# A change to a kernel

A Trainium2 kernel in raw Bass. Each change is traced through the code before it is run; then its result is given, and at the end why.

## The inputs

From the reference program:

~~~python
kernel_name = 'mk_audio_tower_d2_tok_audfeat256_r4_16f496'
~~~

The reference program's inputs, by name, type and shape:

~~~text
x: float32 [64, 375, 16]
L0_tok_W: float32 [64, 256]
L0_tok_b: float32 [64]
L0_tok_gamma: float32 [64]
L0_tok_beta: float32 [64]
L0_attn_Wq: float32 [64, 64]
L0_attn_bq: float32 [64]
L0_attn_Wk: float32 [64, 64]
L0_attn_bk: float32 [64]
L0_attn_Wv: float32 [64, 64]
L0_attn_bv: float32 [64]
L0_attn_Wl: float32 [64, 64]
L0_attn_bl: float32 [64]
L0_attn_gamma: float32 [64]
L0_attn_beta: float32 [64]
L0_ffn_router_w: float32 [32, 64]
L0_ffn_router_b: float32 [32]
L0_ffn_W1: float32 [32, 64, 16]
L0_ffn_b1: float32 [32, 16]
L0_ffn_W2: float32 [32, 16, 64]
L0_ffn_b2: float32 [32, 64]
L1_attn_kw1: float32 [64, 64]
L1_attn_kb1: float32 [64]
L1_attn_kw2: float32 [32, 64]
L1_attn_kb2: float32 [32]
L1_attn_qw1: float32 [64, 64]
L1_attn_qb1: float32 [64]
L1_attn_qw2: float32 [32, 64]
L1_attn_qb2: float32 [32]
L1_attn_vw: float32 [64, 64]
L1_attn_vb: float32 [64]
L1_ffn_sW1: float32 [64, 64]
L1_ffn_sb1: float32 [64]
L1_ffn_sW2: float32 [64, 128]
L1_ffn_sb2: float32 [128]
L1_ffn_sW3: float32 [128, 64]
L1_ffn_sb3: float32 [64]
L1_ffn_eW1: float32 [4, 64, 128]
L1_ffn_eb1: float32 [4, 128]
L1_ffn_eW2: float32 [4, 128, 64]
L1_ffn_eb2: float32 [4, 64]
L1_ffn_eW3: float32 [4, 64, 64]
L1_ffn_eb3: float32 [4, 64]
L1_ffn_gW: float32 [64, 4]
L1_ffn_gb: float32 [4]
~~~

## The kernel

This version passes the check below. Parts that the changes do not touch are left out, as marked.

~~~python
from contextlib import ExitStack
import numpy as np
import concourse.bass as bass
from concourse import mybir
B, SEQ, FEAT = 64, 375, 16
PATCH, STRIDE, D = 16, 8, 64
TOK = (SEQ - PATCH) // STRIDE + 1
BLOCKS = TOK + PATCH // STRIDE - 1
P = 128
HALVES = P // D
HB = B // HALVES
CHUNKS = 4
CB = HB // CHUNKS
CW = CB * TOK
PADW = CW + D - TOK
CJ = CB // 2
TT = 60
NT = CW // (2 * TT)
NE, NH = 32, 16
MT = NE * NH // P
KP = 32
SH1, SH2, EH1, EH2, EX = 64, 128, 128, 64, 4
BANKS = 8
BIG = 2.0 ** 100
EPS = 1e-5
PI = float(np.float32(np.pi))
F32 = mybir.dt.float32
F32R = mybir.dt.float32r
BF16 = mybir.dt.bfloat16
ALU = mybir.AluOpType
ACT = mybir.ActivationFunctionType
LN_EXP = "natural_log_exp_and_others"
AX = mybir.AxisListType
PACK = [
    ("tokW", P), ("center", P), ("tokb", 1), ("tokg", 1), ("tokbeta", 1),
    ("mean", P), ("Wq", P), ("Wk", P), ("Wv", P), ("Wl", P), ("bq", 1), ("bk", 1), ("bv", 1), ("bl", 1),
    ("bng", 1), ("bnb", 1), ("avg", P), ("ident", P),
    ("router", HALVES * NE), ("routerb", HALVES * NE), ("rank", HALVES * NE),
    ("W1", MT * P), ("M1", MT * P), ("W2", MT * D), ("B2", HALVES * P),
    ("kw1", P), ("qw1", P), ("kw2", P), ("qw2", P), ("vw", P), ("vb", CB * D), ("causal", TOK),
    ("kb1", 1), ("qb1", 1), ("kb2", 1), ("qb2", 1), ("fold", 1), ("sbias", 1),
    ("gW", HALVES * EX), ("gb", HALVES * EX), ("grank", HALVES * EX),
    ("sW1", P), ("sW2", HALVES * P), ("sW3", D), ("eW1", EX * P), ("eW2", EX * D),
    ("eW3", 2 * D), ("eB3", P), ("gsel", HALVES * 2 * P),
    ("sb1", 1), ("sb2", 1), ("sb3", 1), ("eb1", EX), ("eb2", 2),
]
COL, WIDTH = {}, dict(PACK)
_at = 0
for _n, _w in PACK:
    COL[_n] = _at
    _at += _w
PACKW = _at
CUT1 = COL["mean"]
CUT2 = COL["router"]
HID_ACT, HID_DVE = (0, 1, 3, 5, 6), (2, 4, 7)
GT_AT, GATES_IN = 3, ((), (0, 1), (2,), (3,))
E1_ACT = ((0, 1, 3, 4, 5, 7), (0, 2, 4, 6), (0, 2, 4, 6), (0, 2, 4, 6))
RELU_ACT = 2
LG_BEHIND, LG_AT = 3, 1
BN_AFTER = 1
OH_AT = 4
AHEAD = 2
def live(c):
    return 0 <= c < CHUNKS
def psum_plan():
    plan, uses, drains, release, count = {}, [0] * BANKS, [0] * BANKS, [0] * BANKS, 0
    readers = {"k": 2}
    def fill(tile, hold=8):
        nonlocal count
        b = release.index(min(release))
        after = drains[b] + readers.get(tile[0], 1)
        plan[tile] = (b, uses[b], drains[b], after)
        uses[b] += 1
        drains[b] = after
        release[b] = count + hold
        count += 1
    fill("setup", 1)
    for s in range(CHUNKS + 9):
        for tile, behind, hold in (("tok", 0, 12), ("var0", 1, 4), ("cen1", 2, 12), ("var1", 3, 4), ("q", 4, 4),
                                   ("k", 4, 5), ("s", 5, 7), ("v", 5, 5), ("pta", 7, 5), ("ptb", 7, 5),
                                   ("pv", 8, 5), ("wl", 9, 5)):
            if live(s - behind):
                fill((tile, s - behind), hold)
    for c in range(CHUNKS):
        if c == BN_AFTER:
            fill("bn1", 4)
        fill(("cen2", c), 12)
    for s in range(CHUNKS + 4):
        for tile, behind, hold in (("lg", LG_BEHIND, 7), ("var2", 1, 3)):
            if live(s - behind) and (tile, s - behind) != ("lg", CHUNKS - 1):
                fill((tile, s - behind), hold)
    for c in range(CHUNKS + 6):
        if live(c):
            for i in range(HALVES * MT):
                if c == 0 and i == 0:
                    fill(("oh", 0, 0), 4), fill(("oh", 0, 1), 4)
                fill(("hid", c, i))
                if c == 0 and i == max(LG_AT, AHEAD - 1):
                    fill(("lg", CHUNKS - 1), 7)
                if i == OH_AT and live(c + 1):
                    fill(("oh", c + 1, 0), 6), fill(("oh", c + 1, 1), 6)
        if live(c - 1):
            fill(("moe", c - 1), 6)
        if live(c - 2):
            fill(("cen3", c - 2), 16)
        if live(c - 3):
            fill(("var3", c - 3), 4)
        if live(c - 6):
            fill(("q1", c - 6), 6)
        if live(c - 5):
            fill(("k1", c - 5), 6)
        if c == 7:
            fill(("v3", 0), 5)
    for c in range(CHUNKS):
        fill(("k2", c)), fill(("q2", c))
    for c in range(1, CHUNKS):
        fill(("v3", c), 5)
    for s in range(CHUNKS + 4):
        for tile, behind, hold in (("st", 0, 4), ("ret", 1, 4), ("cen4", 2, 9), ("var4", 3, 3), ("s1", 4, 4)):
            if tile == "s1" and s == 4:
                fill("gate", 12)
            if live(s - behind):
                fill((tile, s - behind), hold)
    for c in range(CHUNKS):
        fill(("s2a", c)), fill(("s2b", c))
    for c in range(CHUNKS + 1):
        if live(c):
            for i in range(HALVES * EX):
                fill(("e1", c, i))
                if i == GT_AT:
                    for g in GATES_IN[c]:
                        fill(("gt", g), 8)
        if c:
            for i in (0, 2):
                fill(("e2", c - 1, i)), fill(("e2", c - 1, i + 1)), fill(("g", c - 1, i)), fill(("g", c - 1, i + 1))
            fill(("fin", c - 1))
    return plan
def audio_tower_kernel(nc, xblk, wpack, out):
    plan = psum_plan()
    each = range(CHUNKS)
    with ExitStack() as ctx:
        def sb(name, *free, dt=F32):
            return ctx.enter_context(nc.sbuf_tensor(name, [P, *free], dt))
        def sem(name):
            return ctx.enter_context(nc.semaphore(name))
        bank = [ctx.enter_context(nc.psum_tensor(f"bank{i}", [P, 512], F32)) for i in range(BANKS)]
        filled = [sem(f"filled{i}") for i in range(BANKS)]
        drained = [sem(f"drained{i}") for i in range(BANKS)]
        GT = CHUNKS * NT * HALVES
        W = sb("W", PACKW)
        X = sb("X", CHUNKS, HALVES, CB, BLOCKS)
        tokW = sb("tokW_centred", 2 * D + 1)
        eps = sb("eps", 1)
        sq = sb("sq", CHUNKS, CW)
        lnv = sb("lnv", CHUNKS, CW)
        rstd = sb("rstd", CHUNKS, CW)
        z = sb("z", CHUNKS, CW)
        h0 = sb("h0", CHUNKS, CW)
        x1 = sb("x1", CHUNKS, PADW)
        q = sb("q", CHUNKS, PADW)
        diag = sb("diag", CHUNKS, CB, HALVES, TOK)
        v = sb("v", CHUNKS, CJ, HALVES, D)
        mx = sb("mx", CHUNKS, CB)
        e = sb("e", CHUNKS, PADW)
        rsum = sb("rsum", CHUNKS, CB)
        rinv = sb("rinv", CHUNKS, CB)
        pT = sb("pT", CHUNKS, CB, 2, TOK)
        stats = sb("stats", CHUNKS, 6)
        bn = sb("bn", 12)
        h01 = sb("h01", CHUNKS, CW)
        x2 = sb("x2", CHUNKS, PADW)
        lmx = sb("lmx", CHUNKS, NT * HALVES)
        first = sb("first", CHUNKS, NT * HALVES, NE)
        onehot = sb("onehot", 2, NT, HALVES, 2, NE, dt=BF16)
        xs = sb("xs", 2, HALVES, CHUNKS, CW, dt=F32R)
        ident_b = sb("ident_b", P, dt=BF16)
        ident_r = sb("ident_r", P, dt=F32R)
        w1s = sb("w1s", 2, MT, P, dt=F32R)
        e1s = sb("e1s", 2, EX, P, dt=F32R)
        center_r = sb("center_r", P, dt=F32R)
        b2s = sb("b2s", HALVES, P, dt=F32R)
        b3s = sb("b3s", P, dt=F32R)
        gsel = sb("gsel", 4, P, dt=F32R)
        hid = sb("hid", 2, HALVES * MT, CW)
        gl = sb("gl", GT, EX)
        ga = sb("ga", GT, EX)
# ... lines 187 to 205 left out
        def w(name, lo=0, n=None, rows=slice(0, P)):
            n = WIDTH[name] if n is None else n
            return W[rows, COL[name] + lo:COL[name] + lo + n]
# ... lines 209 to 211 left out
        CONSTANTS = 9
# ... lines 213 to 229 left out
        def ps(tile, rows=slice(0, P), n=CW):
            return bank[plan[tile][0]][rows, 0:n]
        def claim(pe, tile):
            b, use, before, _ = plan[tile]
            if use:
                pe.wait_ge(drained[b], before)
        def full(tile):
            return filled[plan[tile][0]]
        def arrived(eng, tile):
            b, use, _, _ = plan[tile]
            eng.wait_ge(filled[b], use + 1)
        def free(tile):
            return drained[plan[tile][0]]
        def evacuated(eng, tile):
            b, _, _, after = plan[tile]
            eng.wait_ge(drained[b], after)
        def y_wait(eng, c):
            eng.wait_ge(*((y_ready, c + 1) if c < RELU_ACT else (y2_ready, c - RELU_ACT + 1)))
# ... lines 248 to 250 left out
        def _(sp):
# ... lines 252 to 256 left out
            for r in range(2):
                for c in each:
                    n = CHUNKS * r + c
                    if r:
                        arrived(sp, ("hid", c, HALVES * MT - 1))
                    for part, src, ready, count in ((0, xh, xh_ready, n + 1), (1, xl, xl_ready[c], r + 1)):
                        sp.wait_ge(ready, count)
# ... lines 264 to 273 left out
        def _(pe):
            mm = nc.tensor.matmul
            def centre(i, src, c):
                t = (f"cen{i}", c)
                claim(pe, t)
                mm(ps(t), w("center"), src[:, c, 0:CW], start=True, stop=True).then_inc(full(t), 1)
            def centre_parts(i, c):
                t = (f"cen{i}", c)
                pe.wait_ge(weights_split, SPLITS)
                pe.wait_ge(hlo_ready, c + 1)
                claim(pe, t)
                mm(ps(t), center_r[:, :], hh[:, c, :], start=True, stop=False)
                mm(ps(t), center_r[:, :], hlo[:, c, :], start=False, stop=True).then_inc(full(t), 1)
            def variance(i, c):
                pe.wait_ge(sq_ready[i], c + 1)
                t = (f"var{i}", c)
                claim(pe, t)
                mm(ps(t), w("mean"), sq[:, c, :], start=True, stop=True).then_inc(full(t), 1)
            def values(t, x, weight):
                claim(pe, t)
                c = t[1]
                for b in range(CB):
                    j, s = b // 2, b % 2
                    last = mm(bank[plan[t][0]][half[s], j * P:j * P + P], x[:, c, b * TOK:b * TOK + D],
                              w(weight), start=True, stop=True)
                last.then_inc(full(t), 1)
            def products(t, stationary, diagonal):
                claim(pe, t)
                c = t[1]
                for b in range(CB):
                    j, s = b // 2, b % 2
                    last = mm(bank[plan[t][0]][half[s], 2 * j * TOK:2 * (j + 1) * TOK],
                              stationary[:, c, b * TOK:b * TOK + D], diagonal[:, c, b, :, :], start=True, stop=True)
                last.then_inc(full(t), 1)
            def weighted_values(t, pairs):
                claim(pe, t)
                c = t[1]
                for j in range(CJ):
                    for h in range(HALVES):
                        last = mm(bank[plan[t][0]][half[h], 2 * j * TOK:2 * (j + 1) * TOK],
                                  v[:, c, j, h, :], pairs[:, c, HALVES * j + h, :, :], start=True, stop=True)
                last.then_inc(full(t), 1)
# ... lines 316 to 379 left out
            def router_logits(c):
                t = ("lg", c)
                pe.wait_ge(w_loaded[2], 16)
                evacuated(pe, ("cen2", c))
                claim(pe, t)
                for i in range(2 * NT):
                    u, r = i // 2, i % 2
                    last = mm(bank[plan[t][0]][half[r], u * HALVES * NE:(u + 1) * HALVES * NE],
                              x2[:, c, i * TT:i * TT + D], w("router"), start=True, stop=True)
                last.then_inc(full(t), 1)
            for s in range(CHUNKS + 4):
                if live(s):
                    y_wait(pe, s)
                    mm(ps(("cen2", s)), w("center"), hl[:, s, 0:CW], start=False, stop=True).then_inc(full(("cen2", s)), 1)
                if 0 <= s - LG_BEHIND < CHUNKS - 1:
                    router_logits(s - LG_BEHIND)
                if live(s - 1):
                    variance(2, s - 1)
            def one_hot_rows(c):
                pe.wait_ge(oh_ready, c + 1)
                for h in range(HALVES):
                    t = ("oh", c, h)
                    claim(pe, t)
                    for u in range(NT):
                        last = mm(bank[plan[t][0]][half[1], 2 * u * TT:2 * (u + 1) * TT],
                                  onehot[:, c % 2, u, h].rearrange("p i e -> p (i e)"),
                                  ident_b[:, :].rearrange("p (s t) -> p s t", s=2)[:, :, 0:TT], start=True, stop=True)
                    last.then_inc(full(t), 1)
            def hidden(c, i):
                t = ("hid", c, i)
                claim(pe, t)
                mm(ps(t), w1s[:, 0, i % MT, :], xs[:, 0, i // MT, c, :], start=True, stop=False)
            def hidden_own(c, i):
                t = ("hid", c, i)
                mm(ps(t), w1s[:, 1, i % MT, :], xs[:, 1, i // MT, c, :], start=False, stop=True).then_inc(full(t), 1)
            for c in range(CHUNKS + 6):
                if live(c):
# ... lines 417 to 422 left out
                    for h in range(HALVES):
                        evacuated(pe, ("oh", c, h))
                    for i in range(HALVES * MT):
                        if i >= AHEAD:
                            hidden(c, i)
                        hidden_own(c, i)
                        if c == 0 and i == LG_AT:
                            router_logits(CHUNKS - 1)
                        if i == OH_AT and live(c + 1):
                            one_hot_rows(c + 1)
                if live(c - 1):
                    t = ("moe", c - 1)
                    claim(pe, t)
                    for h in range(HALVES):
                        mm(ps(t), b2s[:, h, :], xs[:, 1, h, c - 1, :], start=(h == 0), stop=False)
                    for m in range(MT):
                        for h in range(HALVES):
                            evacuated(pe, ("hid", c - 1, h * MT + m))
                            last = mm(ps(t, half[h]), w("W2", m * D, D), hid[:, (c - 1) % 2, h * MT + m, :],
                               start=False, stop=(m == MT - 1))
                    last.then_inc(full(t), 1)
                if live(c - 2):
# ... lines 445 to 516 left out
                                              ident_r[:, :].rearrange("p (s t) -> p s t", s=2)[:, :, 0:TT],
                                              start=True, stop=True)
                                last.then_inc(full(t), 1)
                if c:
                    evacuated(pe, ("gt", c - 1))
                    for h in range(HALVES):
                        for pair in range(2):
                            i = 2 * h + pair
                            t = ("e2", c - 1, i)
                            claim(pe, t)
                            for j in range(2):
                                x = 2 * pair + j
                                evacuated(pe, ("e1", c - 1, h * EX + x))
                                last = mm(ps(t, half[j]), w("eW2", x * D, D), hid[:, (c - 1) % 2, h * EX + x, :],
                                          start=True, stop=True)
                            last.then_inc(full(t), 1)
                        for pair in range(2):
                            i = 2 * h + pair
                            t = ("g", c - 1, i)
                            claim(pe, t)
                            mm(ps(t), gsel[:, i, :], gT[:, c - 1, :], start=True, stop=True).then_inc(full(t), 1)
                    t = ("fin", c - 1)
                    claim(pe, t)
                    mm(ps(t), b3s[:, :], gT[:, c - 1, :], start=True, stop=False)
                    for h, n in enumerate(("s2a", "s2b")):
                        evacuated(pe, (n, c - 1))
                        mm(ps(t, half[h]), w("sW3"), s2[h][:, c - 1, :], start=False, stop=False)
                    for pair in range(2):
                        for h in range(HALVES):
                            evacuated(pe, ("g", c - 1, 2 * h + pair))
                            last = mm(ps(t, half[h]), w("eW3", pair * D, D), ge[:, (c - 1) % 2, 2 * h + pair, :],
                                      start=False, stop=(pair == 1))
                    last.then_inc(full(t), 1)
        @block.scalar
        def _(act):
            f = nc.scalar.activation
            def square(i, tile, c, bias=0.0):
                arrived(act, (tile, c))
                f(sq[:, c, :], ps((tile, c)), ACT.Square, bias=bias).then_inc(sq_ready[i], 1)
            def log_variance(i, c):
                t = (f"var{i}", c)
                arrived(act, t)
                f(lnv[:, c, :], ps(t), ACT.Ln, bias=eps[:, 0:1]).then_inc(free(t), 1)
            def deviation(i, c):
                evacuated(act, (f"var{i}", c))
                f(rstd[:, c, :], lnv[:, c, :], ACT.Exp, scale=-0.5).then_inc(rstd_ready[i], 1)
            def split_hi(x, tile, c):
                evacuated(act, (tile, c))
                f(xh[:, c, :], x[:, c, 0:CW], ACT.Copy).then_inc(xh_ready, 1)
            act.dma_start(X[:, 0], xblk[:, 0]).then_inc(x_loaded[0], 16)
            act.preload_act_table_set(LN_EXP)
            act.wait_ge(constants, 1)
            evacuated(act, "setup")
            for s in range(CHUNKS + 9):
                if live(s):
                    square(0, "tok", s, tokW[:, 2 * D:2 * D + 1])
                if live(s - 1):
                    log_variance(0, s - 1)
                if live(s - 1):
                    deviation(0, s - 1)
                if live(s - 2):
                    square(1, "cen1", s - 2)
                if live(s - 3):
                    log_variance(1, s - 3)
                if live(s - 3):
                    deviation(1, s - 3)
                if live(s - 4):
                    c = s - 4
                    act.wait_ge(w_loaded[1], 16)
                    arrived(act, ("q", c))
                    f(q[:, c, 0:CW], ps(("q", c)), ACT.Identity, bias=w("bq")).then_inc(free(("q", c)), 1)
                    act.wait_ge(constants, CONSTANTS)
                    arrived(act, ("k", c))
                    f(diag[half[1], c, :, 1, :], ps(("k", c), half[1]).rearrange("p (b t) -> p b t", t=TOK),
                      ACT.Identity, bias=w("bk", rows=half[1])).then_inc(free(("k", c)), 1)
                if live(s - 5):
                    c = s - 5
                    evacuated(act, ("s", c))
                    f(e[:, c, 0:CW], e[:, c, 0:CW], ACT.Exp, scale=1.0 / D).then_inc(e_ready, 1)
                    arrived(act, ("v", c))
                    f(v[:, c].rearrange("p j h d -> p (j h d)"), ps(("v", c), n=CB * D), ACT.Copy)\
                        .then_inc(free(("v", c)), 1)
                if live(s - 7):
                    c = s - 7
                    arrived(act, ("pta", c))
                    for r in range(2):
                        rows = slice(D * r, D * r + TOK)
                        last = f(pT[rows, c, 0:4, r, :],
                                 bank[plan[("pta", c)][0]][rows, :].rearrange("p (g s n) -> p g s n", s=2, n=D)[:, :, r, 0:TOK],
                                 ACT.Copy)
                    last.then_inc(free(("pta", c)), 1)
                if live(s - 9):
                    c = s - 9
                    act.wait_ge(stats_ready, c + 1)
                    f(hl[:, c, 0:CW], ps(("wl", c)), ACT.Identity, bias=w("bl")).then_inc(free(("wl", c)), 1)
            act.wait_ge(bn_step, 4)
            f(bn[:, 5:6], bank[plan["bn1"][0]][:, 1:2], ACT.Ln, bias=bn[:, 4:5]).then_inc(free("bn1"), 1)
            evacuated(act, "bn1")
            f(bn[:, 6:7], bn[:, 5:6], ACT.Exp, scale=-0.5).then_inc(bn_rstd, 1)
            act.wait_ge(bn_step, 6)
            for c in range(RELU_ACT):
                f(hl[:, c, 0:CW], hl[:, c, 0:CW], ACT.Relu, bias=bn[:, 8:9], scale=bn[:, 7:8]).then_inc(y_ready, 1)
            def route_rows(c):
                for h in range(HALVES):
                    t = ("oh", c, h)
                    arrived(act, t)
                    f(xs[half[1], 1, h, c, :], ps(t, half[1]), ACT.Copy).then_inc(free(t), 1)
            for s in range(CHUNKS + 2):
                if live(s):
                    square(2, "cen2", s)
                if live(s - 1):
                    log_variance(2, s - 1)
                if s == CHUNKS + 1:
                    route_rows(0)
                if live(s - 2):
                    split_hi(x2, "cen2", s - 2)
                if live(s - 1):
                    deviation(2, s - 1)
            for c in range(CHUNKS + 4):
                if 0 <= c - 2 < CHUNKS - 1:
                    evacuated(act, ("moe", c - 2))
                    f(hh[:, c - 2, :], h2[:, c - 2, :], ACT.Copy).then_inc(hh_ready, 1)
                if live(c):
                    if c >= 2:
                        arrived(act, ("moe", c - 2))
                    for i in HID_ACT:
                        t = ("hid", c, i)
                        arrived(act, t)
                        f(hid[:, c % 2, i, :], ps(t), ACT.Relu).then_inc(free(t), 1)
                        if i == OH_AT - 1 and live(c + 1):
                            route_rows(c + 1)
                if live(c - 2):
                    square(3, "cen3", c - 2)
                if live(c - 3):
                    log_variance(3, c - 3)
                    deviation(3, c - 3)
            act.preload_act_table(ACT.Tanh)
            for c in each:
                for n, dst in (("k1", k1), ("q1", q1)):
                    arrived(act, (n, c))
                    f(dst[:, c, 0:CW], ps((n, c)), ACT.Tanh, bias=w(n[0] + "b1")).then_inc(free((n, c)), 1)
            for c in each:
                for n, dst in (("k2", kf), ("q2", qf)):
                    arrived(act, (n, c))
                    f(dst[:, c, 0:CW], ps((n, c)), ACT.Tanh, bias=w(n[0] + "b2")).then_inc(free((n, c)), 1)
            act.preload_act_table(ACT.Sin)
            for c in each:
                act.wait_ge(k_folded, c + 1)
                f(kf[:, c, 0:CW], kf[:, c, 0:CW], ACT.Sin, bias=w("sbias"), scale=PI).then_inc(kf_ready, 1)
                act.wait_ge(q_folded, c + 1)
                for h in range(HALVES):
                    last = f(diag[half[h], c, :, h, :], qf[half[h], c, 0:CW].rearrange("p (b t) -> p b t", t=TOK),
                             ACT.Sin, bias=w("sbias", rows=half[h]), scale=PI)
                last.then_inc(qf_ready, 1)
            act.preload_act_table_set(LN_EXP)
            for s in range(2, CHUNKS + 4):
                if live(s - 2):
                    square(4, "cen4", s - 2)
                if live(s - 3):
                    log_variance(4, s - 3)
                    deviation(4, s - 3)
                if live(s - 4):
                    c = s - 4
                    split_hi(x4, "cen4", c)
                    arrived(act, ("s1", c))
                    f(s1[:, c, :], ps(("s1", c)), ACT.Relu, bias=w("sb1")).then_inc(free(("s1", c)), 1)
            act.wait_ge(gate_step, 2)
            f(ga[:, :, :], gl[:, :, :], ACT.Exp).then_inc(gate_exp, 1)
            for c in each:
                for h, n in enumerate(("s2a", "s2b")):
                    arrived(act, (n, c))
                    f(s2[h][:, c, :], ps((n, c)), ACT.Relu, bias=w("sb2")).then_inc(free((n, c)), 1)
            act.wait_ge(gate_step, 17)
            f(gs[:, 5, :], gs[:, 4, :], ACT.Exp).then_inc(gate_exp, 1)
            for c in range(CHUNKS + 1):
                if c < CHUNKS:
                    if c >= 2:
                        arrived(act, ("e2", c - 2, 3))
                    for i in E1_ACT[c]:
                        t = ("e1", c, i)
                        arrived(act, t)
                        f(hid[:, c % 2, i, :], ps(t), ACT.Relu, bias=w("eb1", i % EX, 1)).then_inc(free(t), 1)
                        if i == 4 and c == 1:
                            t = ("gt", 0)
                            arrived(act, t)
                            f(gT[:, 0, :], ps(t), ACT.Copy).then_inc(free(t), 1)
                if c:
                    for i in range(4):
                        t = ("e2", c - 1, i)
                        arrived(act, t)
                        if c >= 3:
                            evacuated(act, ("g", c - 3, i))
                        f(e2[:, (c - 1) % 2, i, :], ps(t), ACT.Relu, bias=w("eb2", i % 2, 1)).then_inc(free(t), 1)
        @block.gpsimd
        def _(pool):
            pool.memset(eps[:, :], EPS).then_inc(constants, 1)
            for t in (x1, q, e, x2):
                pool.memset(t[:, :, CW:PADW], 0.0).then_inc(constants, 1)
            pool.memset(twice[:, :, :, :, TOK:D].rearrange("p c g i m -> p (c g i) m"), 0.0).then_inc(constants, 1)
            for t in (diag, pT):
                pool.memset(t[:, :, :, :, :], 0.0).then_inc(constants, 1)
            pool.memset(gp[:, :, :, :].bitcast(F32), 0.0).then_inc(constants, 1)
            for c in each:
                pool.wait_ge(h0_ready, c + 1)
                evacuated(pool, ("cen1", c))
                pool.tensor_tensor(h01[:, c, :], h0[:, c, :], x1[:, c, 0:CW], ALU.add).then_inc(h01_ready, 1)
            for c in each:
                pool.wait_ge(inv_ready, c + 1)
                pool.tensor_tensor(twice[:, c, :, 1, 0:TOK], e[:, c, 0:CW].rearrange("p (g m) -> p g m", m=TOK),
                                   rinv[:, c, :].rearrange("p (g o) -> p g o", o=1).broadcast_to([P, CB, TOK]),
                                   ALU.mult).then_inc(p_ready[1], 1)
            pool.wait_ge(w_loaded[1], 16)
            pool.tensor_copy(ident_b[:, :], w("ident")).then_inc(weights_split, 1)
            pool.wait_ge(w_loaded[2], 16)
            n = 1
            def split_lo(x, c, count):
                pool.wait_ge(xh_ready, count)
                pool.tensor_tensor(xl[:, c, :], x[:, c, 0:CW], xh[:, c, :], ALU.subtract).then_inc(xl_ready[c], 1)
            for name, dst in (("W1", w1s[:, 0].rearrange("p m k -> p (m k)")),
                              ("M1", w1s[:, 1].rearrange("p m k -> p (m k)")),
                              ("B2", b2s[:, :, :].rearrange("p h m -> p (h m)")),
                              ("ident", ident_r), ("center", center_r), ("gsel", gsel), ("eW1", e1s), ("eB3", b3s[:, :])):
                if name == "ident":
                    assert n == SPLITS1
                    for c in each:
                        split_lo(x2, c, c + 1)
                src = w(name)
                if name in ("ident", "center", "gsel"):
                    flat = dst[:, :] if name != "gsel" else dst[:, :, :].rearrange("p i m -> p (i m)")
                    pool.tensor_copy(flat, src).then_inc(weights_split, 1)
                    n += 1
                elif name in ("W1", "M1", "B2", "eB3"):
                    pool.tensor_copy(dst, src).then_inc(weights_split, 1)
                    n += 1
                    for rows in {"W1": (), "M1": (half[0], slice(D + NE, P)), "B2": (slice(D + NE, P),), "eB3": (half[1],)}[name]:
                        pool.wait_ge(weights_split, n)
                        pool.tensor_tensor(dst[rows], w(name, rows=rows), dst[rows], ALU.subtract)\
                            .then_inc(weights_split, 1)
                        n += 1
                else:
                    hi, lo = (dst[:, i].rearrange("p x m -> p (x m)") for i in range(2))
                    pool.tensor_copy(hi, src).then_inc(weights_split, 1)
                    n += 1
                    pool.wait_ge(weights_split, n)
                    pool.tensor_tensor(lo, src, hi, ALU.subtract).then_inc(weights_split, 1)
                    n += 1
                pool.wait_ge(weights_split, n)
            assert n == SPLITS
            for c in range(CHUNKS - 1):
                pool.wait_ge(hh_ready, c + 1)
                pool.tensor_tensor(hlo[:, c, :], h2[:, c, :], hh[:, c, :], ALU.subtract).then_inc(hlo_ready, 1)
# ... lines 768 to 770 left out
        def _(dve):
            tt, ts, stt = nc.vector.tensor_tensor, nc.vector.tensor_scalar, nc.vector.scalar_tensor_tensor
            def across(column, n):
                return column.rearrange("p (g o) -> p g o", o=1).broadcast_to([column.shape[0], column.shape[1], n])
            def normalise(i, dst, c):
                dve.wait_ge(rstd_ready[i], c + 1)
                t = (f"cen{i}", c)
                tt(dst[:, c, 0:CW], ps(t), rstd[:, c, :], ALU.mult).then_inc(free(t), 1)
# ... lines 779 to 794 left out
                    dve.wait_ge(w_loaded[1], 16)
                    dve.wait_ge(constants, CONSTANTS)
                    arrived(dve, ("k", c))
                    ts(diag[half[0], c, :, 0, :], ps(("k", c), half[0]).rearrange("p (b t) -> p b t", t=TOK),
                       w("bk", rows=half[0]), None, ALU.add).then_inc(free(("k", c)), 1)
                if live(s - 5):
                    c = s - 5
                    arrived(dve, ("s", c))
                    scores = ps(("s", c)).rearrange("p (b m) -> p b m", b=CB)
                    nc.vector.reduce_max(mx[:, c, :], scores, AX.X).then_inc(max_ready, 1)
                    dve.wait_ge(max_ready, c + 1)
                    tt(e[:, c, 0:CW].rearrange("p (b m) -> p b m", b=CB), scores, across(mx[:, c, :], TOK),
                       ALU.subtract).then_inc(free(("s", c)), 1)
                if live(s - 6):
                    c = s - 6
                    ec = e[:, c, 0:CW].rearrange("p (b m) -> p b m", b=CB)
                    dve.wait_ge(e_ready, c + 1)
                    nc.vector.reduce_sum(rsum[:, c, :], ec, AX.X).then_inc(sum_ready, 1)
                    dve.wait_ge(sum_ready, c + 1)
                    nc.vector.reciprocal(rinv[:, c, :], rsum[:, c, :]).then_inc(inv_ready, 1)
                    dve.wait_ge(inv_ready, c + 1)
                    tt(twice[:, c, :, 0, 0:TOK], ec, across(rinv[:, c, :], TOK), ALU.mult).then_inc(p_ready[0], 1)
                if live(s - 7):
                    c = s - 7
                    arrived(dve, ("ptb", c))
                    for r in range(2):
                        rows = slice(D * r, D * r + TOK)
                        last = nc.vector.tensor_copy(
                            pT[rows, c, 4:8, r, :],
                            bank[plan[("ptb", c)][0]][rows, :].rearrange("p (g s n) -> p g s n", s=2, n=D)[:, :, r, 0:TOK])
                    last.then_inc(free(("ptb", c)), 1)
                if live(s - 8):
                    c = s - 8
                    arrived(dve, ("pv", c))
                    ts(at[:, c, :], ps(("pv", c)), w("bv"), None, ALU.add).then_inc(free(("pv", c)), 1)
                if live(s - 9):
                    c = s - 9
                    arrived(dve, ("wl", c))
                    nc.vector.bn_stats(stats[:, c, :], ps(("wl", c))).then_inc(stats_ready, 1)
            dve.wait_ge(stats_ready, CHUNKS)
            nc.vector.bn_aggr(bn[:, 0:2], stats[:, :, :]).then_inc(bn_step, 1)
            arrived(dve, "bn1")
            mean = bank[plan["bn1"][0]][:, 0:1]
            tt(bn[:, 3:4], bn[:, 0:1], mean, ALU.subtract).then_inc(bn_step, 1)
            stt(out=bn[:, 2:3], in0=mean, scalar=-1.0, in1=w("bl"), op0=ALU.mult, op1=ALU.subtract).then_inc(bn_step, 1)
            dve.wait_ge(bn_step, 2)
            stt(out=bn[:, 4:5], in0=bn[:, 3:4], scalar=bn[:, 3:4], in1=eps[:, 0:1], op0=ALU.mult, op1=ALU.add)\
                .then_inc(bn_step, 1)
            dve.wait_ge(bn_rstd, 1)
            tt(bn[:, 7:8], bn[:, 6:7], w("bng"), ALU.mult).then_inc(bn_step, 1)
            dve.wait_ge(bn_step, 5)
            stt(out=bn[:, 8:9], in0=bn[:, 2:3], scalar=bn[:, 7:8], in1=w("bnb"), op0=ALU.mult, op1=ALU.add)\
                .then_inc(bn_step, 1)
            dve.wait_ge(bn_step, 6)
            for c in range(RELU_ACT, CHUNKS):
                evacuated(dve, ("wl", c))
                ts(hl[:, c, 0:CW], hl[:, c, 0:CW], bn[:, 7:8], bn[:, 8:9], ALU.mult, ALU.add).then_inc(y_step, 1)
            for c in range(RELU_ACT, CHUNKS):
                dve.wait_ge(y_step, c - RELU_ACT + 1)
                ts(hl[:, c, 0:CW], hl[:, c, 0:CW], 0.0, None, ALU.max).then_inc(y2_ready, 1)
            for c in each:
                y_wait(dve, c)
                dve.wait_ge(h01_ready, c + 1)
                tt(h1[:, c, :], h01[:, c, :], hl[:, c, 0:CW], ALU.add).then_inc(h1_ready, 1)
            def logits(c):
                t = ("lg", c)
                arrived(dve, t)
                tt(lg[:, c].rearrange("p (u h) e -> p u (h e)", u=NT),
                   ps(t, n=NT * HALVES * NE).rearrange("p (u g) -> p u g", u=NT),
                   w("routerb").rearrange("p (o g) -> p o g", o=1).broadcast_to([P, NT, HALVES * NE]),
                   ALU.add).then_inc(free(t), 1)
            def largest(c):
                evacuated(dve, ("lg", c))
                nc.vector.reduce_max(lmx[:, c, :], lg[:, c], AX.X).then_inc(route_step[c], 1)
            def mark(c):
                dve.wait_ge(route_step[c], 1)
                tt(first[:, c], lg[:, c], across(lmx[:, c, :], NE), ALU.is_equal).then_inc(route_step[c], 1)
            def rank_marks(c):
                dve.wait_ge(route_step[c], 2)
                by_tile = first[:, c].rearrange("p (u h) e -> p u (h e)", u=NT)
                tt(by_tile, by_tile, w("rank").rearrange("p (o g) -> p o g", o=1).broadcast_to([P, NT, HALVES * NE]),
                   ALU.mult).then_inc(route_step[c], 1)
            def first_rank(c):
                dve.wait_ge(route_step[c], 3)
                nc.vector.reduce_max(lmx[:, c, :], first[:, c], AX.X).then_inc(route_step[c], 1)
            def one_hot(c):
                dve.wait_ge(route_step[c], 4)
                if c >= 2:
                    arrived(dve, ("oh", c - 2, 1))
                groups = NT * HALVES
                tt(onehot[:, c % 2].rearrange("p u h i e -> p (u h) i e"),
                   first[:, c].rearrange("p g (i e) -> p g i e", i=1).broadcast_to([P, groups, 2, NE]),
                   lmx[:, c, :].rearrange("p (g i e) -> p g i e", i=1, e=1).broadcast_to([P, groups, 2, NE]),
                   ALU.is_equal).then_inc(oh_ready, 1)
            normalise(2, x2, 0)
            logits(0)
            largest(0)
            normalise(2, x2, 1)
            mark(0)
            rank_marks(0)
            first_rank(0)
            normalise(2, x2, 2)
            one_hot(0)
            logits(1)
            largest(1)
            normalise(2, x2, 3)
            mark(1)
            logits(2)
            rank_marks(1)
            largest(2)
            first_rank(1)
            logits(3)
            one_hot(1)
            mark(2)
            largest(3)
            rank_marks(2)
            mark(3)
            first_rank(2)
            rank_marks(3)
            one_hot(2)
            first_rank(3)
            for c in range(CHUNKS + 4):
                if live(c):
                    if c >= 2:
                        arrived(dve, ("moe", c - 2))
                    for i in HID_DVE:
                        t = ("hid", c, i)
                        arrived(dve, t)
                        ts(hid[:, c % 2, i, :], ps(t), 0.0, None, ALU.max).then_inc(free(t), 1)
                    if c == 0:
                        one_hot(3)
                if live(c - 1):
                    t = ("moe", c - 1)
                    arrived(dve, t)
                    stt(out=h2[:, c - 1, :], in0=ps(t), scalar=0.0, in1=h1[:, c - 1, :],
                        op0=ALU.max, op1=ALU.add).then_inc(free(t), 1)
                if live(c - 3):
                    normalise(3, x3, c - 3)
            def layer1_values(c):
                t = ("v3", c)
                arrived(dve, t)
                tt(v[:, c].rearrange("p j h d -> p (j h d)"), ps(t, n=CB * D), w("vb"), ALU.add).then_inc(free(t), 1)
            layer1_values(0)
            for c in each:
                for n, folded, dst in (("k2", k_folded, kf), ("q2", q_folded, qf)):
                    evacuated(dve, (n, c))
                    stt(out=dst[:, c, 0:CW], in0=dst[:, c, 0:CW], scalar=w("fold"), in1=dst[:, c, 0:CW],
                        op0=ALU.mult, op1=ALU.min).then_inc(folded, 1)
            for c in range(1, CHUNKS):
                layer1_values(c)
            for s in range(CHUNKS + 4):
                if live(s):
                    t = ("st", s)
                    arrived(dve, t)
                    for r in range(2):
                        rows = slice(D * r, D * r + TOK)
                        last = tt(pT[rows, s, :, r, :], ps(t, rows).rearrange("p (g n) -> p g n", n=TOK),
                                  w("causal", rows=rows).rearrange("p (o n) -> p o n", o=1).broadcast_to([TOK, CB, TOK]),
                                  ALU.mult)
                    last.then_inc(free(t), 1)
                if live(s - 1):
                    t = ("ret", s - 1)
                    arrived(dve, t)
                    tt(h3[:, s - 1, :], ps(t), h2[:, s - 1, :], ALU.add).then_inc(free(t), 1)
                if live(s - 3):
                    normalise(4, x4, s - 3)
            arrived(dve, "gate")
            G = slice(0, P)
            tt(gl[G].rearrange("p (t h) e -> p t (h e)", h=HALVES),
               ps("gate", G, GT * EX).rearrange("p (t g) -> p t g", g=HALVES * EX),
               w("gb", rows=G).rearrange("p (o g) -> p o g", o=1).broadcast_to([P, GT // HALVES, HALVES * EX]),
               ALU.add).then_inc(free("gate"), 1)
            evacuated(dve, "gate")
            rank = w("grank", 0, EX, G).rearrange("p (o e) -> p o e", o=1).broadcast_to([P, GT, EX])
            nc.vector.reduce_max(gs[G, 0, :], gl[G], AX.X).then_inc(gate_step, 1)
            dve.wait_ge(gate_step, 1)
            tt(gl[G], gl[G], across(gs[G, 0, :], EX), ALU.subtract).then_inc(gate_step, 1)
            dve.wait_ge(gate_exp, 1)
            nc.vector.reduce_sum(gs[G, 1, :], ga[G], AX.X).then_inc(gate_step, 1)
            dve.wait_ge(gate_step, 3)
            nc.vector.reciprocal(gs[G, 2, :], gs[G, 1, :]).then_inc(gate_step, 1)
            dve.wait_ge(gate_step, 4)
            tt(ga[G], ga[G], across(gs[G, 2, :], EX), ALU.mult).then_inc(gate_step, 1)
            dve.wait_ge(gate_step, 5)
            nc.vector.reduce_max(gs[G, 0, :], ga[G], AX.X).then_inc(gate_step, 1)
            dve.wait_ge(gate_step, 6)
            tt(gc[G], ga[G], across(gs[G, 0, :], EX), ALU.is_equal).then_inc(gate_step, 1)
            dve.wait_ge(gate_step, 7)
            tt(gc[G], gc[G], rank, ALU.mult).then_inc(gate_step, 1)
            dve.wait_ge(gate_step, 8)
            nc.vector.reduce_max(gs[G, 3, :], gc[G], AX.X).then_inc(gate_step, 1)
            dve.wait_ge(gate_step, 9)
            tt(gm1[G], gc[G], across(gs[G, 3, :], EX), ALU.is_equal).then_inc(gate_step, 1)
            dve.wait_ge(gate_step, 10)
            stt(out=gl[G], in0=gm1[G], scalar=-2.0, in1=ga[G], op0=ALU.mult, op1=ALU.add).then_inc(gate_step, 1)
            dve.wait_ge(gate_step, 11)
            nc.vector.reduce_max(gs[G, 1, :], gl[G], AX.X).then_inc(gate_step, 1)
            dve.wait_ge(gate_step, 12)
            tt(gc[G], gl[G], across(gs[G, 1, :], EX), ALU.is_equal).then_inc(gate_step, 1)
            dve.wait_ge(gate_step, 13)
            tt(gc[G], gc[G], rank, ALU.mult).then_inc(gate_step, 1)
            dve.wait_ge(gate_step, 14)
            nc.vector.reduce_max(gs[G, 3, :], gc[G], AX.X).then_inc(gate_step, 1)
            dve.wait_ge(gate_step, 15)
            tt(gm2[G], gc[G], across(gs[G, 3, :], EX), ALU.is_equal).then_inc(gate_step, 1)
            tt(gs[G, 4, :], gs[G, 1, :], gs[G, 0, :], ALU.subtract).then_inc(gate_step, 1)
            dve.wait_ge(gate_exp, 2)
            ts(gs[G, 6, :], gs[G, 5, :], 1.0, None, ALU.add).then_inc(gate_step, 1)
            dve.wait_ge(gate_step, 18)
            nc.vector.reciprocal(gs[G, 2, :], gs[G, 6, :]).then_inc(gate_step, 1)
            dve.wait_ge(gate_step, 19)
            tt(gs[G, 7, :], gs[G, 5, :], gs[G, 2, :], ALU.mult).then_inc(gate_step, 1)
            tt(gm1[G], gm1[G], across(gs[G, 2, :], EX), ALU.mult).then_inc(gate_step, 1)
            dve.wait_ge(gate_step, 20)
            tt(gm2[G], gm2[G], across(gs[G, 7, :], EX), ALU.mult).then_inc(gate_step, 1)
            dve.wait_ge(gate_step, 22)
            tt(gsum[G], gm1[G], gm2[G], ALU.add).then_inc(gate_step, 1)
            dve.wait_ge(gate_step, 23)
            gates = gsum[:, :, :].rearrange("p (t h) e -> p t (h e)", h=HALVES)
            parts = gp[:, :, :, :].rearrange("p c u (r k g) -> p (c u) r k g", r=2, g=HALVES * EX)
            hi, lo = parts[:, :, :, 0, :], parts[:, :, :, 1, :]
            gates = gates.rearrange("p t (r g) -> p t r g", r=1).broadcast_to([P, CHUNKS * NT, 2, HALVES * EX])
            nc.vector.tensor_copy(hi, gates).then_inc(gate_step, 1)
            dve.wait_ge(gate_step, 24)
            tt(lo, gates, hi, ALU.subtract).then_inc(gp_ready, 1)
            for c in range(CHUNKS + 1):
                if c < CHUNKS:
                    if c >= 2:
                        arrived(dve, ("e2", c - 2, 3))
                    for i in range(HALVES * EX):
                        if i not in E1_ACT[c]:
                            t = ("e1", c, i)
                            arrived(dve, t)
                            ts(hid[:, c % 2, i, :], ps(t), w("eb1", i % EX, 1), 0.0, ALU.add, ALU.max)\
                                .then_inc(free(t), 1)
                        if i == 5 and c:
                            t = ("gt", c)
                            arrived(dve, t)
                            nc.vector.tensor_copy(gT[:, c, :], ps(t)).then_inc(free(t), 1)
                if c:
                    for i in range(4):
                        t = ("g", c - 1, i)
                        arrived(dve, t)
                        evacuated(dve, ("e2", c - 1, i))
                        tt(ge[:, (c - 1) % 2, i, :], ps(t), e2[:, (c - 1) % 2, i, :], ALU.mult).then_inc(free(t), 1)
                    t = ("fin", c - 1)
                    arrived(dve, t)
                    stt(out=res[:, c - 1, :], in0=ps(t), scalar=w("sb3"), in1=h3[:, c - 1, :],
                        op0=ALU.add, op1=ALU.add).then_inc(free(t), 1)
def pack_weights(a):
    pack = np.zeros((P, PACKW), np.float32)
    def put(name, block, row=0, lo=0):
        pack[row:row + block.shape[0], COL[name] + lo:COL[name] + lo + block.shape[1]] = block
    def both(name, block):
        for h in range(HALVES):
            put(name, block, D * h, block.shape[1] * h)
    def column(name, vec, lo=0):
        for r in range(0, P, len(vec)):
            put(name, vec[:, None], r, lo)
# ... lines 1054 to 1067 left out
    pack[:, COL["avg"]:COL["avg"] + P] = np.tile(np.float32(0.5) * eye, (2, 2))
    put("ident", np.eye(P, dtype=np.float32))
    both("router", a["L0_ffn_router_w"].T)
    put("routerb", np.tile(a["L0_ffn_router_b"], (P, HALVES)))
    put("rank", np.tile(np.arange(NE, 0, -1, dtype=np.float32), (P, HALVES)))
# ... lines 1073 to 1081 left out
    for r in (D, D + NE):
        put("M1", own.reshape(NE, NE * NH), r)
    for m in range(MT):
        put("W2", w2[m * P:m * P + P], 0, m * D)
    for n in "kq":
        both(n + "w1", a[f"L1_attn_{n}w1"].T)
        both(n + "w2", np.tile(a[f"L1_attn_{n}w2"].T, (1, 2)))
# ... lines 1089 to 1091 left out
    put("vb", np.tile(a["L1_attn_vb"], (P, CB)))
# ... lines 1093 to 1098 left out
    put("gb", np.tile(a["L1_ffn_gb"], (P, HALVES)))
    put("grank", np.tile(np.arange(EX, 0, -1, dtype=np.float32), (P, HALVES)))
# ... lines 1101 to 1120 left out
def kernel(**inputs):
# ... lines 1122 to 1127 left out
    args = [nc.dram_tensor(n, v.shape, F32, kind="ExternalInput").ap() for n, v in arrays.items()]
    out = nc.dram_tensor("out", (P, CHUNKS, CW), F32, kind="ExternalOutput").ap()
# ... lines 1130 to 1134 left out
~~~

## The check

Each version is built for the chip and then run in the instruction-level simulator with its race detector on. The run must end, and the outputs must be finite and agree with the reference within bounds. A version can fail by a data race, a semaphore race, a deadlock, NaN or inf, wrong values, a read of memory that it has not written, or a refusal by the build. The simulator fills memory that was never written with NaN and refuses most reads of bytes that still belong to an earlier tile.

## Change 1, to the kernel above

~~~diff
--- before.py
+++ after.py
@@ -56,9 +56,9 @@
 GT_AT, GATES_IN = 3, ((), (0, 1), (2,), (3,))
 E1_ACT = ((0, 1, 3, 4, 5, 7), (0, 2, 4, 6), (0, 2, 4, 6), (0, 2, 4, 6))
 RELU_ACT = 2
-LG_BEHIND, LG_AT = 3, 1
+LG_BEHIND, LG_AT = 3, 3
 BN_AFTER = 1
-OH_AT = 4
+OH_AT = 5
 AHEAD = 2
 def live(c):
     return 0 <= c < CHUNKS
~~~

### Trace

1. The hunk has two edits.
 - `LG_AT` goes 1 to 3. It moves the plan entry `fill(("lg", CHUNKS - 1), 7)` and the tensor queue's `router_logits(CHUNKS - 1)` within chunk 0, touching one PSUM bank and its `filled`/`drained` counts.
 - `OH_AT` goes 4 to 5. It moves the fills of `("oh", c + 1, 0)` and `("oh", c + 1, 1)`, the call `one_hot_rows(c + 1)` on the tensor queue, and the condition `i == OH_AT - 1` guarding `route_rows(c + 1)` on the scalar queue.
 - No shape or buffer size changes.

2. `LG_AT`, plan against issue order. The plan fills the tile at `i == max(LG_AT, AHEAD - 1)` = max(3, 1) = 3, after hid(0,0) to hid(0,3). The tensor queue calls `hidden(c, i)` in the loop for `i >= AHEAD`, then `hidden_own`, then at `i == LG_AT` = 3 the logits. The claims for hid(0,2) and hid(0,3) thus come before the one for lg(3), and hid(0,4) after, as planned. The issue of the first two hidden tiles lies in left-out lines 417 to 422; `AHEAD` is unchanged.

3. Could the later lg(3) make a circle with the vector queue? That queue runs `logits(3)` before the loop that drains hid tiles 2, 4 and 7. The danger is lg(3) being placed in a bank whose drain comes after `logits(3)`.
 - Let oh(0,0) be fill number n. The two oh tiles have releases n+4 and n+5; hid(0,0) to hid(0,3) are fills n+2 to n+5, with releases n+10 to n+13.
 - lg(3) is fill n+6 and takes the smallest release. The four hid banks hold the largest ones: cen2(3) is fill n-8 with hold 12, release n+4, and the lg and var2 fills after it end no later than about n+6.
 - So lg(3) lands on no hid bank. Earlier oh(0), cen2, var2 and lg tiles are drained by `route_rows(0)`, `normalise`, `log_variance` and earlier `logits`, none of which waits for lg(3). No circle forms.

4. `OH_AT`, plan against tensor queue. Plan: at `i == OH_AT` = 5, after hid(c,5), both oh(c+1) tiles are filled for c = 0, 1, 2. Tensor queue: after `hidden_own(c, 5)` it calls `one_hot_rows(c + 1)`, which claims in the same order, h = 0 then 1. For c = 3, `live(4)` is false on both sides. The two orders agree. `oh_ready >= 2` for c+1 = 1 is met by `one_hot(1)`, which the vector queue issues before its hid loop.

5. Does the scalar queue still drain those tiles? The loop is `for i in HID_ACT:` with `HID_ACT` = (0, 1, 3, 5, 6), and inside it `if i == OH_AT - 1 and live(c + 1): route_rows(c + 1)`.
 - Before the change, OH_AT - 1 = 3, which is in the tuple. Now OH_AT - 1 = 4, which is not: tile 4 belongs to `HID_DVE` = (2, 4, 7).
 - c = 0: i takes 0, 1, 3, 5, 6, so there is no call. c = 1 and c = 2 are the same. At c = 3 `live(4)` is false anyway.
 - The other call is `if s == CHUNKS + 1: route_rows(0)`, covering chunk 0 only. `route_rows` for chunks 1, 2 and 3 is therefore never issued.

6. What waits on it? `route_rows` carries the only printed increment for an oh tile, `.then_inc(free(t), 1)`. In `psum_plan` an oh tile has one reader, so its `after` is `before + 1`.
 - The tensor queue at c = 1 runs `for h in range(HALVES): evacuated(pe, ("oh", c, h))`, that is `wait_ge(drained[b], after)` for oh(1,0).
 - Can another tile's drain on that bank supply the missing count? Every later user of the bank must pass `claim`, which waits for `drained[b]` to reach the same `after`. Drains before it total only `before`. The count stays one short.

7. Does this stop the machine? The tensor queue blocks at this wait, or earlier if hid(0,6), hid(0,7) or an ahead tile claims that bank. hidden_own(1,0) follows the wait, so `filled` never rises for hid(1,0). The scalar queue then stands at `arrived(act, ("hid", 1, 0))` and the vector queue at `arrived(dve, ("hid", 1, 2))`. None can release another.

8. Would wrong data show first? The missing write is `xs[half[1], 1, h, 1, :]`, read by `hidden_own(1, ·)` after the blocked wait, so that read is never reached. Chunk 0 uses `route_rows(0)` and is intact. The moved lg tile was closed in step 3.

9. Forecast: the condition on index 4 inside a loop that skips 4 removes the oh drains for chunks 1 to 3, on every schedule. The tensor queue waits for ever for oh(1,0), so the version hangs.

Verdict before the run: it deadlocks (chance of passing: 2 in 100).

### Result

The version deadlocked.

~~~text
DeadlockException: Deadlock detected!
simulate(): machine quiescent with 22 timeline(s) still parked — deadlock:
  core 0 I-1440: parked on SemWait { wait: SyncWait { sync_type: semaphore, id: 103, ant_name: Some("filled3"), wait_mode: sem_ge_imm, wait_value: Some(10), wait_reg: None }, receive_overhead_ns: 8 }
  core 0 I-1765: parked on SemWait { wait: SyncWait { sync_type: semaphore, id: 174, ant_name: Some("hh_ready"), wait_mode: sem_ge_imm, wait_value: Some(1), wait_reg: None }, receive_overhead_ns: 35 }
[cut]
~~~

## Trying a fix

Step 5 found this fault. The parked `hh_ready` wait for 1 is Pool's first, fed by ACT only at c = 2; `filled3` >= 10 names no engine, and the message is cut. Repair: call `route_rows(c + 1)` at an index in `HID_ACT`; `OH_AT` itself, 5, is one.

~~~diff
--- before.py
+++ after.py
@@ -644,5 +644,5 @@
                         arrived(act, t)
                         f(hid[:, c % 2, i, :], ps(t), ACT.Relu).then_inc(free(t), 1)
-                        if i == OH_AT - 1 and live(c + 1):
+                        if i == OH_AT and live(c + 1):
                             route_rows(c + 1)
                 if live(c - 2):
~~~

Index 5 is in `HID_ACT`, so chunks 1 to 3 get their oh drains again. The tensor queue issues hid(c,5) before these oh tiles, so draining tile 5 first makes no circle. By the printed plan the oh tiles take banks whose earlier drains do not wait for this call; oh(1,1), for one, reuses the bank of hid(0,0) or hid(0,1), which ACT has drained. The left-out issue of the ahead tiles is the remaining risk. Chance of passing: 92 in 100.

The patched version passed the check.

The run confirms that restoring the drains for chunks 1 to 3 ends the hang; the patched version was not run on a chip, and neither `LG_AT` = 3 nor `OH_AT` = 5 ran alone. The patch cures the fault and keeps both edits, giving up only the guard's old offset of one. `OH_AT` itself now needs a value in `HID_ACT`.

## Why change 1 failed

The rule comes from the code: a drain guarded by an index comparison happens only if its loop takes that index, while the waits on that drain stand regardless. `OH_AT` = 4 protected these lines, because its guard value 3 is in `HID_ACT`. A chip would hang too: the Trainium skill's page on debugging hangs names unsatisfiable semaphore waits as a cause.

The trace in hindsight. The forecast was right; step 5 decided it, and step 6 rightly excluded another drain supplying the count. One phrase of step 1 is too narrow: fill n+4 was lg(3) and is now hid(0,2), so moving lg(3) in the plan also changes the bank of hid(0,2) and shifts later choices, not "one PSUM bank" alone; nothing after it rests on that phrase.

Step 7 left open an earlier block at a claim. Following the plan, oh(1,0) and oh(1,1) are fills n+9 and n+10 with releases n+15 and n+16; hid(0,6) and hid(0,7) take banks of release n+11 and n+12, and the first two tiles of chunk 1 take n+13. So the `evacuated` wait stops the queue first. The ahead tiles' issue rests on left-out lines, as step 2 said. The patched version keeps `LG_AT` = 3 and passed, which agrees with step 3.

To carry over. When a position constant is changed, check every loop that compares an index with it: a loop over a partial tuple of indices may never take the new value, and the drain guarded there silently disappears while its waits remain.
